# A change to a kernel

A Trainium2 kernel in raw Bass. Each change is traced through the code before it is run; then its result is given, and at the end why.

## The inputs

From the reference program:

~~~python
kernel_name = 'mk_xattn_ffn_d2_seqx_r8_12bbb5'
~~~

The reference program's inputs, by name, type and shape:

~~~text
x: float32 [4, 512, 128]
ctx_1024: float32 [4, 32, 128]
L0_xattn_ln_m_g: float32 [128]
L0_xattn_ln_m_b: float32 [128]
L0_xattn_ln_l_g: float32 [128]
L0_xattn_ln_l_b: float32 [128]
L0_xattn_Wq: float32 [128, 1024]
L0_xattn_Wkv: float32 [128, 2048]
L0_xattn_Wout: float32 [1024, 128]
L0_ffn_router_w: float32 [128, 8]
L0_ffn_router_b: float32 [8]
L0_ffn_w1: float32 [8, 128, 1024]
L0_ffn_w2: float32 [8, 512, 128]
L1_xattn_w_q: float32 [128, 128]
L1_xattn_w_kv: float32 [128, 16]
L1_xattn_w_concat: float32 [128, 128]
L1_ffn_Wr: float32 [128, 8]
L1_ffn_Wg: float32 [8, 128, 256]
L1_ffn_Wu: float32 [8, 128, 256]
L1_ffn_Wd: float32 [8, 256, 128]
~~~

## The kernel

This version passes the check below. Parts that the changes do not touch are left out, as marked.

~~~python
from contextlib import ExitStack
import concourse.bass as bass
from concourse import mybir
F32 = mybir.dt.float32
F32R = mybir.dt.float32r
I32 = mybir.dt.int32
U32 = mybir.dt.uint32
ALU = mybir.AluOpType
ACT = mybir.ActivationFunctionType
AX = mybir.AxisListType
P = 128
BANK = 512
EPS = 1e-5
class Steps:
    def __init__(self, sem, names):
        self.sem, self.names = sem, names
    def at(self, run, name):
        return self.sem, run * len(self.names) + self.names.index(name) + 1
def rounds(background, order, steps, lanes):
    for _ in range(steps):
        for job in background[:lanes]:
            try:
                name = next(job)
            except StopIteration:
                background.remove(job)
                continue
            if name is not None:
                order.append(name)
def build(nc, x, ctx, lnm_g, lnm_b, lnl_g, lnl_b, Wq, Wkv, Wout, rw, rb, w1, w2, cq, ckv, cc, Wr, Wg, Wu, Wd, out):
    B, S, D = x.shape
    M = ctx.shape[1]
    INNER = Wq.shape[1]
    DH = 64
    H = INNER // DH
    E = rw.shape[1]
    F_B = w2.shape[1]
    F_D = Wd.shape[1]
    HC = 16
    DC = D // HC
    TPB = S // P
    NT = B * TPB
    KT = S // P
    TOPS_OF = TPB + 1
    PAIRS = H // 2
    N = B * S
    ROW = D + 2
    TILES_B = (N - E) // P + E
    TILES_D = (2 * N - E) // P + E
    KNOWN = [(B - 1, B), (2, 3, B)]
    FIRST = [(0, *(-(-((w + 1) * k * S - E * (P - 1)) // P) - w for k in KNOWN[w][:-1])) for w in range(2)]
    EARLY = [FIRST[0][1], FIRST[1][1]]
    LAG = (1, 2)
    GROUP = 4
    RING = 12
    OTS = GROUP + 2
    ALL = B * PAIRS
    assert D == P and B * M == P and S == BANK and HC * M == BANK
    with ExitStack() as stack:
        def sb(name, *shape, dt=F32):
            return stack.enter_context(nc.sbuf_tensor(name, [P, *shape], dt))
        def sem(name):
            return stack.enter_context(nc.semaphore(name))
        X = sb("X", NT, D)
        NRM = sb("NRM", TPB, ROW)
        WC = sb("WC", 4, D)
        WKREP = WC[:, 3, :]
        CTX, CTXN, CT = (WC[:, i, :] for i in range(3))
        STATS = sb("STATS", B, TPB, 6)
        MV = sb("MV", B, TPB, 2)
        RSTD = sb("RSTD", B, TPB)
        NMR = sb("NMR", B, TPB)
        MINUS_HALF = sb("MINUS_HALF", TPB)
        IDENT = sb("IDENT", P)
        ONES = sb("ONES", P)
        GAINS = sb("GAINS", 4)
        GROWS = WC[0:4, 3, :]
        XT = sb("XT", S)
        CTH = sb("CTH", P, dt=F32R)
        CTL = sb("CTL", P, dt=F32R)
        CTRAW = sb("CTRAW", P)
        WOUT = sb("WOUT", PAIRS, D)
        KCH = sb("KCH", PAIRS, P, dt=F32R)
        KCF = sb("KCF", PAIRS, P)
        TOPS = sb("TOPS", TPB, 2, 2)
        TOPT = sb("TOPT", P)
        OWN_TILE = sb("OWN_TILE", TPB)
        MINUS = sb("MINUS", P, dt=F32R)
        with ExitStack() as queries:
            QF = queries.enter_context(nc.sbuf_tensor("QF", [P, GROUP, S], F32))
            TOPROW = queries.enter_context(nc.sbuf_tensor("TOPROW", [P, GROUP, S], F32R))
        BIG = sb("BIG", 3, KT * INNER)
        V = BIG[:, 1:3, :].rearrange("p k (t n) -> p k t n", t=KT)
        VC = sb("VC", B, PAIRS // GROUP, P)
        PT = sb("PT", 4, KT, S)
        PTT = PT[:, :, :, :].rearrange("p a k n -> p (a k n)").rearrange("p (r t h n) -> p r t h n", r=2, t=KT, h=2)
        PTC = sb("PTC", 2, 2, S)
        WA = PT[:, 0:2, :, :].rearrange("p a k n -> p (a k n)")[:, 0:3 * INNER]
        PSUMS = sb("PSUMS", 2, 2, S)
        ROWS_F = sb("ROWS_F", GROUP + 1, 32)
        REC = sb("REC", S)
        RECS = sb("RECS", S, dt=F32R)
        SPREAD_F = PT[:, 2, 0, :].rearrange("p (a n) -> p a n", a=GROUP)
        MINUS_F = PT[:, 2, 1, 0:P]
        SPREAD = sb("SPREAD", GROUP, P, dt=F32R)
        OT = sb("OT", OTS, S)
        RW = sb("RW", 2, E)
        RB = sb("RB", E)
        RBT = RB[:, :].unsqueeze(1).broadcast_to([P, TPB, E])
        TIE = sb("TIE", TPB, E)
        ROUT = sb("ROUT", 2, 6, TPB, E)
        RSM = sb("RSM", 2, 8, TPB)
        PLACE = sb("PLACE", 2, 3, TPB, E)
        SLOT = sb("SLOT", 2, 2, TPB, dt=I32)
        RUN = sb("RUN", 2, NT + 1, E)
        LOWER = sb("LOWER", P)
        TOKEN = sb("TOKEN", 2 * NT)
        EMPTY = sb("EMPTY", ROW)
        LIST_ROWS = [E * N + TILES_B * P, E * N + TILES_D * P]
        NUMBERS = [sb(f"NUMBERS_{w}", LIST_ROWS[i] // P, dt=I32)[:, :] for i, w in enumerate("bd")]
        LIN = sb("LIN", E * NT)
        INCL = sb("INCL", E, E)
        TAB = sb("TAB", 4, E)
        ROW_OF = sb("ROW_OF", TILES_D, dt=I32)
        DONE = sb("DONE", E)
        NEXT = sb("NEXT", E)
        LINB = sb("LINB", TILES_D)
        W_OF = sb("W_OF", TILES_D, dt=I32)
        KREP = PT[:, 1, 0, 0:P]
        VREP = sb("VREP", B, DC)
        with ExitStack() as first:
            def sb1(name, *shape):
                return first.enter_context(nc.sbuf_tensor(name, [P, *shape], F32R))
            WH = sb1("WH", 3, INNER)
            WL = sb1("WL", 3, INNER)
            XTH = sb1("XTH", 2, S)
            XTL = sb1("XTL", 2, S)
            QH = sb1("QH", 2, S)
            QL = sb1("QL", 2, S)
            KH = sb1("KH", 2, S)
            KL = sb1("KL", 2, S)
        W2ALL = sb("W2ALL", E * F_B)
        SIL = sb("SIL", 3, BANK)
        XGT = sb("XGT", 3, P)
        XG = sb("XG", RING, ROW)
        PASSED = sb("PASSED", TILES_D, E)
        SHIFT = sb("SHIFT", TILES_D, E)
        HAS = sb("HAS", E, NT)
        TAB8 = sb("TAB8", E, E)
        LINROW = sb("LINROW", 2, TILES_D)
        WS = sb("WS", 4, BANK)
        YS = sb("YS", 8, P)
        CMASK = sb("CMASK", HC)
        CMASK4 = sb("CMASK4", 4)
        CTREP = PT[:, 0, 2, :].rearrange("p (b c k) -> p b c k", b=B, c=4)
        C_BUFS = PTC[:, :, :, :].rearrange("p a b n -> p (a b n)")
        KBD = C_BUFS[:, 0:B * P].rearrange("p (b h k) -> p b h k", b=B, h=4)
        TOPC = C_BUFS[:, BANK:2 * BANK].rearrange("p (t c n) -> p t c n", t=TPB, c=4)
        TOPROWC = C_BUFS[:, 2 * BANK:3 * BANK]
        MINUSC = C_BUFS[:, 3 * BANK:3 * BANK + P]
        VBD = C_BUFS[:, 3 * BANK + P:3 * BANK + P + B * 32].rearrange("p (b n) -> p b n", b=B)
        SUMBD = C_BUFS[:, 3 * BANK + P + B * 32:3 * BANK + P + (B + 1) * 32]
        PSUM = stack.enter_context(nc.psum_tensor("PSUM", [P, 8, BANK], F32))
        W1G, W1U = BIG[:, 0, :], BIG[:, 1, :]
        WGUALL = BIG[:, 0, :]
        WDALL = BIG[:, 1, 0:E * 2 * F_D]
        INTS = [PSUMS[:, 0, i, 0:E * NT].bitcast(I32) for i in range(2)]
        TOKEN_INTS = PSUMS[:, 0, 0, E * NT:E * NT + NT].bitcast(I32)
        NORMS = [BIG[:, 2, i * TPB * ROW:(i + 1) * TPB * ROW] for i in range(2 * B - 1)]
        NORM = [NORMS[b].rearrange("p (t n) -> p t n", t=TPB) for b in range(B)]
        NORM2 = [NORMS[B + b].rearrange("p (t n) -> p t n", t=TPB) for b in range(B - 1)] + [NRM[:, :, :]]
        FEAT = [OT[:, b, :] for b in range(B)]
        QT = [NORMS[b][:, 0:S] for b in range(B)]
        OC = PSUMS[:, :, 0, :]
        def dram(name, rows, width):
            return nc.dram_tensor(name, [rows, width], F32, kind="Internal").ap()
        LIST = [dram("lists_b", E * N + TILES_B * P, ROW), dram("lists_d", E * N + TILES_D * P, ROW)]
        RES = [dram("results_b", N + LIST_ROWS[0], D), dram("results_d", 2 * N + LIST_ROWS[1], D)]
# ... lines 178 to 190 left out
        CONST = Steps(sem("consts"), ["ident0", "ident", "half", "ones", "empty", "numbers", "topt", "minus0", "rows0", "spread0",
# ... lines 192 to 199 left out
        RUN_OF = {name: i for i, name in enumerate(runs)}
        LN = Steps(sem("ln"), ["stats", "aggr"])
        LNP = Steps(sem("ln_pool"), ["eps", "less", "rstd", "bias"])
        s_nrm = sem("normed")
        LNB = [Steps(sem(f"ln_{b}"), ["stats", "aggr"]) for b in range(B)]
        LNBP = [Steps(sem(f"ln_pool_{b}"), ["eps", "less", "rstd", "bias"]) for b in range(B)]
# ... lines 206 to 210 left out
        TURN_OF = {name: i + 1 for i, name in enumerate(turns)}
        s_tr = sem("lane_turned")
        CTD = Steps(sem("ctx_dve"), ["ct", "low", "raw"])
        s_cth = sem("ctx_high")
        XTD = Steps(sem("features_dve"), ["feat", "low"])
# ... lines 216 to 218 left out
        s_spread = sem("spread")
        s_kc, s_kch, s_kcf = sem("context_keys"), sem("context_keys_high"), sem("context_keys_kept")
        s_vctx, s_vc = sem("v_ctx"), sem("v_ctx_kept")
        s_vp, s_v = sem("values"), sem("values_kept")
        s_qk, s_qkh, s_qkl = sem("queries_keys"), sem("qk_high"), sem("qk_low")
        s_top, s_max, s_comb = sem("top_scores"), sem("half_max"), sem("row_max")
        s_topt, s_toprow = sem("max_turned"), sem("max_rows")
        s_sc, s_exp = sem("scores"), sem("exps")
        s_ps = sem("key_tiles_added")
        s_pv, s_ot = sem("pv"), sem("ot_kept")
# ... lines 229 to 242 left out
        TABLES = Steps(sem("tables"), ["has", "used", "mul", "shift", "incl", "incl2", "passed", "moved", "row", "row_of",
                                       "exp", "w_of"])
        EARLY_TABLES = Steps(sem("early_tables"), ["has", "used", "mul", "shift", "incl", "incl2", "passed", "moved", "row",
                                                   "row_of", "exp", "w_of", "done", "next", "base"])
        MID_TABLES = Steps(sem("mid_tables"), EARLY_TABLES.names)
# ... lines 248 to 252 left out
        CMASKS = Steps(sem("masks"), ["one", "from", "head", "topc", "minus0", "minus1", "minus2", "minus3", "minus4"])
        CD = Steps(sem("kv_dve"), ["wk", "ctrep", "krep", "vrep", "mask4"])
        CP = Steps(sem("kv_pe"), ["k", "v"])
        s_kb, s_vb = sem("kb"), sem("vb")
        s_taken = [sem("taken_b"), sem("taken_d")]
        CPP = [Steps(sem(f"c_pe{b}"), ["turn", "q", "top", "topturn", "scores", "sums", "pv", "made"]) for b in range(B)]
        CPA = [Steps(sem(f"c_act{b}"), ["feat", "q", "toprow", "exp0", "exp1"]) for b in range(B)]
        CPD = [Steps(sem(f"c_dve{b}"), ["top0", "top1", "rec", "normed"]) for b in range(B)]
        s_cadd = sem("c_added")
        TAKES_BANKS = {"values", "context_values", "qk", "top", "max_turn", "scores", "context_scores", "context_sums", "spread", "out", "a_turn", "r0_turn", "r0_logits", "r0_run"}
        ITERATION = (
            "E A B PC CA0 C CA1 O0 ADD CS V qk p0 p1 t0 s0 t1 p2 t2 D s1 t3 p3 t4 P0 P2 s2 s3 rows mt O1 OUT "
            "O2 O3").split()
        beside = [{} for _ in range(ALL + 1)]
        def put(i, at, name, a):
            beside[i].setdefault(at, []).append((name, a))
        for g in range(2 * B):
            put(GROUP * g + GROUP - 1, "CS", "context_scores", g)
# ... lines 271 to 302 left out
                put(i + 6, "B", "r0_logits", b - 1)
                put(i + 6, "C", "r0_top", b - 1)
                put(i + 7, "A", "r0_hot", b - 1)
                put(i + 7, "D", "r0_run", b - 1)
        first_top = [("top", (0, c)) for c in range(TOPS_OF)]
        order = [("qk", 0), ("context_keys", 1)] + first_top[0:2] + [("values", (0, 0))] + first_top[2:4] + [("values", (0, 1))]
        order += first_top[4:] + [("max_turn", 0), ("context_kept", 1), ("counters", 0)]
        instead = [[("values", (0, 2))], [], [("values", (0, 3))], [("context_values", 0), ("spread_rounded", 0)]]
        for i in range(ALL):
            for at in ITERATION:
                if at[0] == "s":
                    order.append(("scores", (i, int(at[1]))))
                elif at in ("qk", "mt") and i + 1 < ALL:
                    order.append(("qk" if at == "qk" else "max_turn", i + 1))
                elif at[0] == "t" and i + 1 < ALL:
                    order.append(("top", (i + 1, int(at[1]))))
                elif at[0] == "p":
                    order += [("pv", (i - 1, int(at[1])))] if i else instead[int(at[1])]
                elif at == "rows" and i and i % 2 == 0:
                    order.append(("rows", i - 1))
                else:
                    order += beside[i].get(at, [])
        last = 2 * B - 1
        for at in ITERATION:
# ... lines 327 to 340 left out
        order_a, place, out_at, sums_at = [], 0, {}, {}
# ... lines 342 to 355 left out
        SCORED = {step: i + 1 for i, step in enumerate(scored)}
        def scores_of(i):
            return SCORED["scores", (i, KT - 1)]
        def context_of(g):
            return SCORED["context_scores", g]
        order_c = [(step.rstrip("0123"), int(step[-1])) for step in (
# ... lines 362 to 368 left out
        def rows_done(which, b):
            return s_sent[which][b % 2], 16 * TPB * (which + 1) * (b // 2 + 1)
        def over_e(v):
            return v.unsqueeze(2).broadcast_to([P, TPB, E])
        def stage(which):
            FF, tiles = (F_B, TILES_B) if which == 0 else (F_D, TILES_D)
            return FF, tiles, 0 if which == 0 else TILES_B
        HIDT = WS
        def tables_of(which, j):
            level = FIRST[which].index(j)
            steps = (EARLY_TABLES, MID_TABLES)[level] if level < len(FIRST[which]) - 1 else TABLES
            return steps, which if steps is not MID_TABLES else 0
        def table_made(which, j, name):
            steps, run = tables_of(which, j)
            return steps.at(run, name)
        def tile_banks(which, j):
            if which == 0:
                return (3 if j == 1 else 7, (2, 0)[j % 2], (6, 5)[j % 2]) if j < EARLY[0] else (6 + j % 2, (2, 0)[j % 2], 4 + j % 2)
            return (6, 5)[j] if j < 2 else 7, j % 3, (6, 3)[j % 2], 4 + j % 2
        def fetched(g):
            return s_x[g % 8], 16 * (g // 8 + 1)
        def scattered(g):
            return s_y[g % 8], 16 * (g // 8 + 1)
# ... lines 392 to 430 left out
            def gates_of(first, end):
                sp.dma_start(W1G.rearrange("p (e n) -> p e n", e=E)[:, first:end, :],
                             w1[first:end, :, 0:F_B].rearrange("e p n -> p e n")).then_inc(ld_w1, 16)
# ... lines 434 to 547 left out
            def send(which, b, rows, parts):
                for k, t in parts:
                    pool.indirect_dma_start(
                        LIST[which], bass.IndirectOffsetOnAxis(ap=SLOT[:, b % 2, k, t:t + 1].bitcast(U32), axis=0),
                        rows[k][:, t, :], None).then_inc(s_sent[which][b % 2], 16)
            def scatter(which, j):
                g = stage(which)[2] + j
                pool.wait_ge(s_ysc, g + 1)
                pool.indirect_dma_start(
                    RES[which], bass.IndirectOffsetOnAxis(ap=XG[:, g % RING, D:D + 1].bitcast(U32), axis=0),
                    YS[:, g % 8, :], None).then_inc(s_y[g % 8], 16)
# ... lines 559 to 627 left out
        def scalar_program(act):
            def normalise(run, j, src, dst, n, made=LNP, normed=s_nrm):
                act.wait_ge(*made.at(run, "bias"))
                for t in range(n):
                    last = act.activation(dst(t), src(t), ACT.Identity, scale=RSTD[:, j, t:t + 1], bias=NMR[:, j, t:t + 1])
                last.then_inc(normed, 1)
            def x_of(b):
                return lambda t: X[:, b * TPB + t, :]
            def nrm(t):
                return NRM[:, t, 0:D]
            normalise(RUN_OF["ctx"], 1, lambda t: CTX, lambda t: CTXN, 1)
            def round_weights(w, ld):
                act.wait_ge(ld, 16)
                act.activation(WH[:, w, :], WA[:, w * INNER:(w + 1) * INNER], ACT.Copy).then_inc(s_wh, 1)
            def round_context_keys(part):
                act.wait_ge(s_kc, part + 1)
                act.activation(KCH[:, part * GROUP:(part + 1) * GROUP, :].rearrange("p n m -> p (n m)"), PSUM[:, 7 - part, :],
                               ACT.Copy).then_inc(s_kch, 1)
            def keep_weights(j):
                if j in (0, EARLY[0]):
                    act.wait_ge(*(TABLES if j else EARLY_TABLES).at(0, "w_of"))
                if j == 0:
                    act.wait_ge(ld_w1, 48)
                if j >= 2:
                    act.wait_ge(s_gu, j - 1)
                at = act.value_load(W_OF[0:1, j:j + 1], min_val=0, max_val=(E - 1) * BANK)
                act.activation(WS[:, 2 * (j % 2):2 * (j % 2) + 2, :], BIG[:, 0:2, bass.ds(at, BANK)], ACT.Copy).then_inc(s_ws, 1)
            def silu(which, j):
                FF, n_tiles, before = stage(which)
                g = before + j
                act.wait_ge(s_gu, g + 1)
                if which == 0 and j >= 3 or which == 1 and j < 3:
                    act.wait_ge(s_dn, g - 2)
                act.activation(SIL[:, g % 3, 0:FF], PSUM[:, tile_banks(which, j)[1], 0:FF], ACT.Silu).then_inc(s_sil, 1)
            def keep_hidden(j):
                g = TILES_B + j
                act.wait_ge(s_th, j + 1)
                act.activation(HIDT[:, j % 4, 0:F_D], PSUM[:, tile_banks(1, j)[3], 0:F_D], ACT.Copy).then_inc(s_ht, 1)
            def experts(which, first):
                n_tiles = stage(which)[1]
                if which == 0:
                    keep_weights(first)
                    keep_weights(first + 1)
                for j in range(first, n_tiles + which):
                    if j < n_tiles:
                        silu(which, j)
                    if which == 0 and j + 2 < n_tiles:
                        keep_weights(j + 2)
                    if which == 1 and j > first:
                        keep_hidden(j - 1)
            round_weights(1, ld_wk)
            act.wait_ge(*CTD.at(0, "ct"))
            act.activation(CTH[:, :], CT, ACT.Copy).then_inc(s_cth, 1)
            round_weights(0, ld_wq)
            normalise(RUN_OF["a", 0], 0, x_of(0), nrm, TPB)
            def split_features(b):
                k = b % 2
                act.wait_ge(*XTD.at(b, "feat"))
                if b >= 2:
                    act.wait_ge(s_qk, (b - 1) * PAIRS)
                    act.wait_ge(s_vp, (b - 1) * KT)
                act.activation(XTH[:, k, :], XT[:, :], ACT.Copy).then_inc(s_xth, 1)
            round_context_keys(0)
            split_features(0)
            round_weights(2, ld_wv)
            act.wait_ge(*CONST.at(0, "minus2"))
            act.activation(MINUS[:, :], MINUS_F, ACT.Copy).then_inc(s_const_r, 1)
            for name, a, place, banks in order_a:
                if name == "values":
# ... lines 697 to 700 left out
                    act.activation(V[:, b % 2, kt, :].rearrange("p (a n) -> p a n", a=2), PSUM[:, place:place + 2, :],
                                   ACT.Copy).then_inc(s_v, 1)
                elif name == "context_values":
                    act.wait_ge(s_vctx, 1)
                    act.activation(VC[:, :, :, :].rearrange("p (a b) g n -> p a (b g n)", a=2), PSUM[:, place:place + 2, :],
                                   ACT.Copy).then_inc(s_vc, 1)
                elif name == "context_keys":
                    round_context_keys(a)
                elif name == "spread_rounded":
                    act.wait_ge(*CONST.at(0, "spread"))
                    act.activation(SPREAD[:, :, :], SPREAD_F, ACT.Copy).then_inc(s_const_r, 1)
                elif name == "qk":
                    act.wait_ge(s_qk, a + 1)
                    if a >= 2:
                        act.wait_ge(s_sc, scores_of(a - 2))
                    act.activation(QH[:, a % 2, :], PSUM[:, place, :], ACT.Copy).then_inc(s_qkh, 1)
                    act.activation(KH[:, a % 2, :], PSUM[:, place + 1, :], ACT.Copy).then_inc(s_qkh, 1)
                    if a >= GROUP:
                        act.wait_ge(s_sc, context_of(a // GROUP - 1))
                    act.activation(QF[:, a % GROUP, :], PSUM[:, place, :], ACT.Copy).then_inc(s_qkh, 1)
                elif name == "max_turn":
                    act.wait_ge(s_topt, a + 1)
                    if a >= GROUP:
                        act.wait_ge(s_sc, context_of(a // GROUP - 1))
                    if a == 0:
                        act.wait_ge(*CONST.at(0, "own"))
                    for t in range(TPB):
                        last = act.activation(TOPROW[:, a % GROUP, t * P:(t + 1) * P], PSUM[:, place, 0:P], ACT.Copy,
                                              scale=OWN_TILE[:, t:t + 1])
                    last.then_inc(s_toprow, 1)
                elif name == "scores":
                    i, kt = a
                    act.wait_ge(s_sc, SCORED[name, a])
                    if i >= 2 and kt == 0:
                        act.wait_ge(s_pv, i - 1)
                        act.wait_ge(s_ps, 3 * (i - 1))
                    if i < 2 and kt == 0:
                        act.wait_ge(s_wl, 3)
                    if i == 1 and kt == 0:
                        act.wait_ge(s_const_r, 2)
                    act.activation(PTT[:, i % 2, kt], PSUM[:, place:place + 2, :], ACT.Exp, scale=DH ** -0.5).then_inc(s_exp, 1)
                elif name == "context_scores":
                    act.wait_ge(s_sc, context_of(a))
                    if a >= 2:
                        act.wait_ge(s_bc, 4 * (a - 2) + 2)
                        act.wait_ge(s_rows, GROUP // 2 * (a - 1))
                    act.activation(PTC[:, a % 2], PSUM[:, place:place + 2, :], ACT.Exp, scale=DH ** -0.5).then_inc(s_exp, 1)
                elif name == "pv" and a[1] == KT - 1:
                    i = a[0]
                    act.wait_ge(s_pv, i + 1)
                    if i >= OTS:
                        act.wait_ge(s_out, (i - OTS) // GROUP + 1)
                    act.activation(OT[:, i % OTS, :], PSUM[:, 6, :], ACT.Copy).then_inc(s_ot, 1)
                elif name == "one_over" and a[1] == 0:
                    g = a[0]
                    act.wait_ge(s_rows, GROUP // 2 * (g + 1))
                    if g:
                        act.wait_ge(s_recl, g)
                    act.activation(REC[0:64, :], PSUM[0:64, 7, :], ACT.Copy).then_inc(s_half, 1)
                elif name == "one_over" and a[1] == 3:
                    g = a[0]
                    act.wait_ge(s_rec, 4 * (g + 1))
                    if g:
                        act.wait_ge(s_bc, 4 * g)
                    act.activation(RECS[0:64, :], REC[0:64, :], ACT.Copy).then_inc(s_rech, 1)
                elif name == "a_split":
                    split_features(a)
# ... lines 768 to 785 left out
            for name, a in order_c:
                if name == "c_norm":
                    normalise(0, a, x_of(a), lambda t: NORM[a][:, t, 0:D], TPB, LNBP[a], s_nrmb[a])
                elif name == "c_feat":
                    act.wait_ge(*CPP[a].at(0, "turn"))
                    act.activation(FEAT[a], PSUM[:, 6, :], ACT.Copy).then_inc(CPA[a].sem, 1)
                elif name == "c_q":
                    act.wait_ge(*CPP[a].at(0, "q"))
                    act.activation(QT[a], PSUM[:, 6, :], ACT.Copy).then_inc(CPA[a].sem, 1)
                elif name == "c_topturn":
                    act.wait_ge(*CPP[a].at(0, "topturn"))
                    if a:
                        act.wait_ge(*CPP[a - 1].at(0, "scores"))
                    act.activation(TOPROWC, PSUM[:, 6, :], ACT.Copy).then_inc(CPA[a].sem, 1)
                elif name == "c_scores":
                    act.wait_ge(*CPP[a].at(0, "scores"))
                    if a >= 2:
                        act.wait_ge(*CPP[a - 2].at(0, "pv"))
                    for k in range(2):
                        act.activation(PT[:, 2 + a % 2, 2 * k:2 * k + 2, :], PSUM[:, 2 * k:2 * k + 2, :], ACT.Exp,
                                       scale=DC ** -0.5).then_inc(CPA[a].sem, 1)
                elif name == "r_norm":
                    normalise(1, a, x_of(a), lambda t: NORM[a][:, t, 0:D], TPB, LNBP[a], s_nrmb[a])
                elif name == "r_turn":
                    act.wait_ge(*RP1[a].at(0, "turn"))
                    act.activation(FEAT[a], PSUM[:, 7, :], ACT.Copy).then_inc(RA1[a].sem, 1)
                    act.wait_ge(s_nrmb[a], 2)
                    act.activation(NORM2[a][:, :, 0:D], NORM[a][:, :, 0:D], ACT.Copy)
                    act.wait_ge(s_jp, 1)
                    act.activation(NORM[a][:, :, D].bitcast(I32), TOKEN[:, a * TPB:(a + 1) * TPB], ACT.Copy)
                    act.activation(NORM2[a][:, :, D].bitcast(I32), TOKEN[:, NT + a * TPB:NT + (a + 1) * TPB], ACT.Copy).then_inc(s_copied, 1)
                elif name == "r_rest":
                    act.wait_ge(*RD1[a].at(0, "diff"))
                    act.activation(RSM[:, a % 2, 3], RSM[:, a % 2, 2], ACT.Exp).then_inc(RA1[a].sem, 1)
            experts(1, 0)
        def vector_program(dve):
            def x_of(b):
                return lambda t: X[:, b * TPB + t, :]
            def features(b, bank):
                dve.wait_ge(s_tr, TURN_OF["a", b])
                dve.wait_ge(s_gk, 1)
                if b > 0:
                    dve.wait_ge(s_xth, b)
                    dve.wait_ge(*XTD.at(b - 1, "low"))
                if b > 2:
                    dve.wait_ge(*RP0.at(b - 3, "logits"))
                dve.tensor_scalar(XT[:, :], PSUM[:, bank, :], GAINS[:, 0:1], GAINS[:, 1:2], ALU.mult, ALU.add).then_inc(XTD.sem, 1)
            def split_features(b):
                k = b % 2
                dve.wait_ge(s_xth, b + 1)
                dve.wait_ge(*XTD.at(b, "feat"))
                dve.tensor_tensor(XTL[:, k, :], XT[:, :], XTH[:, k, :].bitcast(F32), ALU.subtract).then_inc(XTD.sem, 1)
            def mean_and_variance(run, j, src, n, lane=LN, normed=s_nrm):
                if run:
                    dve.wait_ge(normed, run)
                for t in range(n):
                    last = dve.bn_stats(STATS[:, j, t, :], src(t))
                last.then_inc(lane.sem, 1)
                dve.wait_ge(*lane.at(run, "stats"))
                for t in range(n):
                    last = dve.bn_aggr(MV[:, j, t, :], STATS[:, j, t, :])
                last.then_inc(lane.sem, 1)
# ... lines 848 to 853 left out
            def rest_of_weights(w, nth):
                dve.wait_ge(s_wh, nth)
                dve.tensor_tensor(WL[:, w, :], WA[:, w * INNER:(w + 1) * INNER], WH[:, w, :].bitcast(F32), ALU.subtract).then_inc(s_wl, 1)
            def keep_context_keys(part):
                dve.wait_ge(s_kch, part + 1)
                dve.tensor_copy(KCF[:, part * GROUP:(part + 1) * GROUP, :].rearrange("p n m -> p (n m)"),
                                PSUM[:, 7 - part, :]).then_inc(s_kcf, 1)
# ... lines 861 to 892 left out
                def after(name):
                    dve.wait_ge(*steps.at(run, name))
                def tell(i):
                    i.then_inc(steps.sem, 1)
# ... lines 897 to 962 left out
            def add_to_x(b, bank, made, added, before):
                xb = X[:, b * TPB:(b + 1) * TPB, :]
                dve.wait_ge(*made)
                if before:
                    dve.wait_ge(*before)
                dve.tensor_tensor(xb, xb, PSUM[:, bank, :].rearrange("p (t n) -> p t n", t=TPB), ALU.add).then_inc(added, 1)
# ... lines 969 to 979 left out
                def after(name):
                    dve.wait_ge(*steps.at(run, name))
                def tell(i):
                    i.then_inc(steps.sem, 1)
# ... lines 984 to 1044 left out
            TABLE_PARTS = ("used", "shift", "passed", "moved", "rows", "columns")
            LATER_PARTS = [(1, part) for part in (*TABLE_PARTS, "base")] + [(2, part) for part in TABLE_PARTS]
            def keep_x(which, j):
                g = stage(which)[2] + j
                dve.wait_ge(s_tx, g + 1)
                if g >= 3 and (which == 0 or j < 3):
                    dve.wait_ge(s_gu, g - 2)
                dve.tensor_copy(XGT[:, g % 3, :], PSUM[:, tile_banks(which, j)[0], 0:P]).then_inc(s_xt, 1)
            def gated(which, j):
                FF, n_tiles, before = stage(which)
                bank = tile_banks(which, j)[1]
                up = PSUM[:, bank + 1, :] if FF == BANK else PSUM[:, bank, FF:2 * FF]
                sl = SIL[:, (before + j) % 3, 0:FF]
                dve.wait_ge(s_sil, before + j + 1)
                dve.tensor_tensor(sl, sl, up, ALU.mult).then_inc(s_hid, 1)
            def scaled(which, j):
                g = stage(which)[2] + j
                dve.wait_ge(s_dn, g + 1)
                if g >= 8:
                    dve.wait_ge(*scattered(g - 8))
                dve.tensor_scalar(YS[:, g % 8, :], PSUM[:, tile_banks(which, j)[2], 0:D], XG[:, g % RING, D + 1:D + 2], None,
                                  ALU.mult).then_inc(s_ysc, 1)
            def experts(which, first):
                n_tiles = stage(which)[1]
# ... lines 1069 to 1079 left out
            for name, a, place, banks in order_a:
# ... lines 1081 to 1099 left out
                    if c < TPB:
                        dve.tensor_reduce(TOPS[:, c, 0, :], PSUM[:, place:place + 2, :], AX.X, ALU.max).then_inc(s_max, 1)
                    else:
                        dve.tensor_reduce(TOPS[:, :, 1, :].rearrange("p t h -> p h t"),
                                          PSUM[:, place:place + 2, 0:TPB * M].rearrange("p h (t n) -> p h t n", t=TPB),
                                          AX.X, ALU.max).then_inc(s_max, 1)
                elif name == "max_turn":
                    dve.wait_ge(s_max, TOPS_OF * (a + 1))
                    if a:
                        dve.wait_ge(s_topt, a)
                    else:
                        dve.wait_ge(*CONST.at(0, "topt"))
                    dve.tensor_reduce(TOPT[:, :].rearrange("p (h n) -> p n h", h=2)[:, 0:TPB, :],
                                      TOPS[:, :, :, :].rearrange("p t a h -> p t h a"), AX.X, ALU.max).then_inc(s_comb, 1)
                elif name == "one_over":
                    g, c = a
                    cols = slice(c * P, (c + 1) * P)
                    if c == 0:
                        dve.wait_ge(s_half, g + 1)
                        dve.tensor_tensor(REC[0:64, :], REC[0:64, :], PSUM[64:128, 7, :], ALU.add).then_inc(s_sums, 1)
                        dve.wait_ge(s_sums, g + 1)
# ... lines 1121 to 1127 left out
                elif name == "spread":
                    dve.wait_ge(s_bc, 4 * (a // GROUP) + 3 + a % GROUP // 2)
                    dve.wait_ge(s_on, 4 * (a // GROUP) + 2)
                    ot = OT[:, a % OTS:a % OTS + 2, :]
                    dve.tensor_tensor(ot, ot, PSUM[:, place:place + 2, :], ALU.mult).then_inc(s_on, 1)
                elif name == "context_add":
                    g, half = a
                    pair = GROUP * g + 2 * half
                    dve.wait_ge(s_bc, 4 * g + half + 1)
                    dve.wait_ge(s_ot, pair + 2)
                    ot = OT[:, pair % OTS:pair % OTS + 2, :]
                    dve.tensor_tensor(ot, ot, PSUM[:, sums_at[a]:sums_at[a] + 2, :], ALU.add).then_inc(s_on, 1)
# ... lines 1140 to 1171 left out
                elif name == "kv_copies":
                    dve.wait_ge(ld_c, 48)
                    dve.tensor_copy(WKREP.rearrange("p (h d) -> p h d", h=HC),
                                    WC[:, 2, 0:DC].unsqueeze(1).broadcast_to([P, HC, DC])).then_inc(CD.sem, 1)
                    dve.wait_ge(s_pv, ALL - 1)
                    dve.wait_ge(s_ps, 3 * (ALL - 1))
                    dve.wait_ge(*CTD.at(0, "raw"))
                    dve.tensor_copy(CTREP[:, :, :, :], CTRAW[:, :].rearrange("p (b k) -> p b k", b=B).unsqueeze(2).broadcast_to(
# ... lines 1180 to 1187 left out
            def take_back(which, k, b):
                xb = X[:, b * TPB:(b + 1) * TPB, :]
                dve.wait_ge(s_back[k][b], 32 if which == 1 and k == 0 else 16)
                if k:
                    dve.wait_ge(s_taken[which], b + 1)
                else:
                    dve.wait_ge(*((s_add, 2 * (b + 1)) if which == 0 else (s_cadd, b + 1)))
                dve.tensor_tensor(xb, xb, PT[:, 2 * k, b, :].rearrange("p (t n) -> p t n", t=TPB), ALU.add).then_inc(s_taken[which], 1)
            for name, a in order_c:
# ... lines 1197 to 1200 left out
                elif name == "c_top":
                    dve.wait_ge(*CPP[a].at(0, "top"))
                    if a:
                        dve.wait_ge(*CPP[a - 1].at(0, "topturn"))
# ... lines 1205 to 1239 left out
        def tensor_program(pe):
            free = {i: None for i in range(8)}
            def claim(*banks):
                for bank in banks:
                    if free[bank]:
                        pe.wait_ge(*free[bank])
            def release(banks, by):
                for bank in banks:
                    free[bank] = by
            def turned(bank, src, n, done):
                claim(bank)
                for t in range(n):
                    last = pe.transpose(PSUM[:, bank, t * P:(t + 1) * P], src(t), IDENT[:, :])
                last.then_inc(done, 1)
            def three(dst, aH, aL, bH, bL):
                pe.matmul(dst, aH, bH, start=True, stop=False)
                pe.matmul(dst, aH, bL, start=False, stop=False)
                return pe.matmul(dst, aL, bH, start=False, stop=True)
            def keep_busy(bank, n):
                claim(bank)
                for _ in range(n):
                    pe.matmul(PSUM[:, bank, :], MINUS[:, :], SPREAD[:, :, :], start=True, stop=True)
            column = [{}, {}]
            def read_column(which, j):
                column[which][j] = pe.value_load(W_OF[0:1, j:j + 1], min_val=0, max_val=(E - 1) * BANK)
            def turn_x(which, j):
                g = stage(which)[2] + j
                bank = tile_banks(which, j)[0]
                pe.wait_ge(*fetched(g))
                claim(bank)
                if j in FIRST[which]:
                    pe.wait_ge(*table_made(which, j, "w_of"))
                    read_column(which, j)
                pe.transpose(PSUM[:, bank, 0:P], XG[:, g % RING, 0:D], IDENT[:, :]).then_inc(s_tx, 1)
                free[bank] = s_xt, g + 1
# ... lines 1275 to 1297 left out
            def turn_h(j):
                g = TILES_B + j
                bank = tile_banks(1, j)[3]
                pe.wait_ge(s_hid, g + 1)
                if j < 2:
                    claim(bank)
                for f in range(F_D // P):
                    last = pe.transpose(PSUM[:, bank, f * P:(f + 1) * P], SIL[:, g % 3, f * P:(f + 1) * P], IDENT[:, :])
                last.then_inc(s_th, 1)
                free[bank] = s_ht, j + 1
# ... lines 1308 to 1336 left out
            pe.wait_ge(ld_g, 64)
            pe.transpose(PSUM[:, 4, 0:4], GROWS, IDENT[0:4, 0:4]).then_inc(s_gt, 1)
            free[4] = s_gk, 1
            pe.wait_ge(s_nrm, RUN_OF["ctx"] + 1)
# ... lines 1341 to 1345 left out
            def turn_nrm(run, bank, free_by):
                pe.wait_ge(s_nrm, run + 1)
                turned(bank, lambda t: NRM[:, t, 0:D], TPB, s_tr)
                free[bank] = free_by
            def context_keys(part):
                claim(7 - part)
                for pr in range(part * GROUP, (part + 1) * GROUP):
                    c = slice(pr * P, (pr + 1) * P)
                    last = three(PSUM[:, 7 - part, pr % GROUP * P:(pr % GROUP + 1) * P], WH[:, 1, c], WL[:, 1, c], CTH[:, :], CTL[:, :])
                last.then_inc(s_kc, 1)
                free[7 - part] = s_kcf, part + 1
# ... lines 1357 to 1361 left out
            for name, a, place, banks in order_a:
# ... lines 1363 to 1417 left out
                                last = pe.matmul(PSUM[:, place + h, t * M:(t + 1) * M], QH[r, i % 2, t * P:(t + 1) * P],
                                                 KCH[r, pr, b * M:(b + 1) * M], start=True, stop=True)
                    last.then_inc(s_top, 1)
                    release(mine, (s_max, TOPS_OF * i + c + 1))
                elif name == "max_turn":
                    pe.wait_ge(s_comb, a + 1)
                    pe.transpose(PSUM[:, place, 0:P], TOPT[:, :], IDENT[:, :]).then_inc(s_topt, 1)
                    release(mine, (s_toprow, a + 1))
                elif name == "scores":
                    i, kt = a
                    k, pr = i % 2, i % PAIRS
                    if kt == 0:
                        pe.wait_ge(s_qkl, 2 * i + 2)
                        if i == 0:
                            pe.wait_ge(s_const_r, 1)
                    for step in range(4):
                        if (kt, step) == (0, 3):
                            pe.wait_ge(s_toprow, i + 1)
                        for h in range(2):
                            r = slice(DH * h, DH * h + DH)
# ... lines 1438 to 1440 left out
                            last = pe.matmul(PSUM[:, place + h, :], lhs, rhs, start=step == 0, stop=step == 3)
                    last.then_inc(s_sc, 1)
                    release(mine, (s_exp, SCORED[name, a]))
                elif name == "context_scores":
# ... lines 1445 to 1449 left out
                    for step in range(2):
                        if step:
                            pe.wait_ge(s_toprow, GROUP * (a + 1))
                        for p in range(GROUP):
                            for h in range(2):
# ... lines 1455 to 1457 left out
                                last = pe.matmul(PSUM[p * M:(p + 1) * M, place + h, :], lhs, rhs, start=step == 0, stop=step == 1)
                    last.then_inc(s_sc, 1)
                    release(mine, (s_exp, context_of(a)))
                elif name == "pv":
                    i, kt = a
                    b, pr = divmod(i, PAIRS)
                    if kt == 0:
                        pe.wait_ge(s_exp, scores_of(i))
                        pe.wait_ge(s_v, (b + 1) * KT)
                        if i:
                            free[6] = s_ot, i
                        claim(6)
                    for h in range(2):
                        cols = slice((2 * pr + h) * DH, (2 * pr + h + 1) * DH)
                        last = pe.matmul(PSUM[DH * h:DH * h + DH, 6, :], V[:, b % 2, kt, cols], PTT[:, i % 2, kt, h, :],
                                         start=kt == 0, stop=kt == KT - 1)
                    if kt == KT - 1:
                        last.then_inc(s_pv, 1)
                        free[6] = s_ot, i + 1
                elif name == "context_sums":
                    g, half = a
                    b = g // 2
                    if half == 0:
                        pe.wait_ge(s_exp, context_of(g))
                    if g == 0:
                        pe.wait_ge(s_vc, 1)
# ... lines 1484 to 1491 left out
                elif name == "rows":
                    g, p = divmod(a, GROUP)
                    pe.wait_ge(s_ps, 3 * (a + 1) if a < ALL - 1 else 3 * a + 1)
                    if p == 1:
                        claim(7)
# ... lines 1497 to 1501 left out
                    if p == GROUP - 1:
                        pe.wait_ge(s_exp, context_of(g))
                        for h in range(2):
                            last = pe.matmul(PSUM[32 * h:32 * h + 32, 7, :], ROWS_F[:, GROUP, :], PTC[:, g % 2, h, :],
# ... lines 1506 to 1657 left out
            def _(eng):
                sync_program(eng)
            @block.gpsimd
            def _(eng):
                pool_program(eng)
            @block.scalar
            def _(eng):
                scalar_program(eng)
            @block.vector
            def _(eng):
                vector_program(eng)
            @block.tensor
            def _(eng):
                tensor_program(eng)
_INS = ['x', 'ctx_1024', 'L0_xattn_ln_m_g', 'L0_xattn_ln_m_b', 'L0_xattn_ln_l_g', 'L0_xattn_ln_l_b', 'L0_xattn_Wq',
        'L0_xattn_Wkv', 'L0_xattn_Wout', 'L0_ffn_router_w', 'L0_ffn_router_b', 'L0_ffn_w1', 'L0_ffn_w2', 'L1_xattn_w_q',
        'L1_xattn_w_kv', 'L1_xattn_w_concat', 'L1_ffn_Wr', 'L1_ffn_Wg', 'L1_ffn_Wu', 'L1_ffn_Wd']
def kernel(**inputs):
# ... lines 1676 to 1681 left out
    for name in _INS:
        a = _np.ascontiguousarray(inputs[name])
        arrays[f"in_{name}"] = a
        args.append(nc.dram_tensor(f"in_{name}", a.shape, _mybir.dt.from_np(a.dtype), kind="ExternalInput").ap())
    shape = _np.shape(inputs["x"])
    args.append(nc.dram_tensor("out_x", shape, _mybir.dt.float32, kind="ExternalOutput").ap())
# ... lines 1688 to 1690 left out
~~~

## The check

Each version is built for the chip and then run in the instruction-level simulator with its race detector on. The run must end, and the outputs must be finite and agree with the reference within bounds. A version can fail by a data race, a semaphore race, a deadlock, NaN or inf, wrong values, a read of memory that it has not written, or a refusal by the build. The simulator fills memory that was never written with NaN and refuses most reads of bytes that still belong to an earlier tile.

## Change 1, to the kernel above

~~~diff
--- before.py
+++ after.py
@@ -259,9 +259,9 @@
         CPA = [Steps(sem(f"c_act{b}"), ["feat", "q", "toprow", "exp0", "exp1"]) for b in range(B)]
         CPD = [Steps(sem(f"c_dve{b}"), ["top0", "top1", "rec", "normed"]) for b in range(B)]
         s_cadd = sem("c_added")
-        TAKES_BANKS = {"values", "context_values", "qk", "top", "max_turn", "scores", "context_scores", "context_sums", "spread", "out", "a_turn", "r0_turn", "r0_logits", "r0_run"}
+        TAKES_BANKS = {"values", "context_values", "qk", "top", "scores", "context_scores", "context_sums", "spread", "out", "a_turn", "r0_turn", "r0_logits", "r0_run"}
         ITERATION = (
-            "E A B PC CA0 C CA1 O0 ADD CS V qk p0 p1 t0 s0 t1 p2 t2 D s1 t3 p3 t4 P0 P2 s2 s3 rows mt O1 OUT "
+            "E A B PC CA0 C CA1 O0 ADD CS V qk p0 p1 t0 s0 t1 p2 t2 D s1 t3 p3 t4 rm P0 P2 s2 s3 rows mt O1 OUT "
             "O2 O3").split()
         beside = [{} for _ in range(ALL + 1)]
         def put(i, at, name, a):
@@ -306,14 +306,14 @@
                 put(i + 7, "D", "r0_run", b - 1)
         first_top = [("top", (0, c)) for c in range(TOPS_OF)]
         order = [("qk", 0), ("context_keys", 1)] + first_top[0:2] + [("values", (0, 0))] + first_top[2:4] + [("values", (0, 1))]
-        order += first_top[4:] + [("max_turn", 0), ("context_kept", 1), ("counters", 0)]
+        order += first_top[4:] + [("row_max", 0), ("max_turn", 0), ("context_kept", 1), ("counters", 0)]
         instead = [[("values", (0, 2))], [], [("values", (0, 3))], [("context_values", 0), ("spread_rounded", 0)]]
         for i in range(ALL):
             for at in ITERATION:
                 if at[0] == "s":
                     order.append(("scores", (i, int(at[1]))))
-                elif at in ("qk", "mt") and i + 1 < ALL:
-                    order.append(("qk" if at == "qk" else "max_turn", i + 1))
+                elif at in ("qk", "rm", "mt") and i + 1 < ALL:
+                    order.append(({"qk": "qk", "rm": "row_max", "mt": "max_turn"}[at], i + 1))
                 elif at[0] == "t" and i + 1 < ALL:
                     order.append(("top", (i + 1, int(at[1]))))
                 elif at[0] == "p":
@@ -718,16 +718,6 @@
                     if a >= GROUP:
                         act.wait_ge(s_sc, context_of(a // GROUP - 1))
                     act.activation(QF[:, a % GROUP, :], PSUM[:, place, :], ACT.Copy).then_inc(s_qkh, 1)
-                elif name == "max_turn":
-                    act.wait_ge(s_topt, a + 1)
-                    if a >= GROUP:
-                        act.wait_ge(s_sc, context_of(a // GROUP - 1))
-                    if a == 0:
-                        act.wait_ge(*CONST.at(0, "own"))
-                    for t in range(TPB):
-                        last = act.activation(TOPROW[:, a % GROUP, t * P:(t + 1) * P], PSUM[:, place, 0:P], ACT.Copy,
-                                              scale=OWN_TILE[:, t:t + 1])
-                    last.then_inc(s_toprow, 1)
                 elif name == "scores":
                     i, kt = a
                     act.wait_ge(s_sc, SCORED[name, a])
@@ -1103,7 +1093,7 @@
                         dve.tensor_reduce(TOPS[:, :, 1, :].rearrange("p t h -> p h t"),
                                           PSUM[:, place:place + 2, 0:TPB * M].rearrange("p h (t n) -> p h t n", t=TPB),
                                           AX.X, ALU.max).then_inc(s_max, 1)
-                elif name == "max_turn":
+                elif name == "row_max":
                     dve.wait_ge(s_max, TOPS_OF * (a + 1))
                     if a:
                         dve.wait_ge(s_topt, a)
@@ -1111,6 +1101,15 @@
                         dve.wait_ge(*CONST.at(0, "topt"))
                     dve.tensor_reduce(TOPT[:, :].rearrange("p (h n) -> p n h", h=2)[:, 0:TPB, :],
                                       TOPS[:, :, :, :].rearrange("p t a h -> p t h a"), AX.X, ALU.max).then_inc(s_comb, 1)
+                elif name == "max_turn":
+                    dve.wait_ge(s_topt, a + 1)
+                    if a == 0:
+                        dve.wait_ge(*CONST.at(0, "own"))
+                    if a >= GROUP:
+                        dve.wait_ge(s_sc, context_of(a // GROUP - 1))
+                    dve.tensor_tensor(TOPROW[:, a % GROUP, :].rearrange("p (t n) -> p t n", t=TPB),
+                                      PSUM[:, 6, 0:P].unsqueeze(1).broadcast_to([P, TPB, P]),
+                                      OWN_TILE[:, :].unsqueeze(2).broadcast_to([P, TPB, P]), ALU.mult).then_inc(s_toprow, 1)
                 elif name == "one_over":
                     g, c = a
                     cols = slice(c * P, (c + 1) * P)
@@ -1421,8 +1420,9 @@
                     release(mine, (s_max, TOPS_OF * i + c + 1))
                 elif name == "max_turn":
                     pe.wait_ge(s_comb, a + 1)
-                    pe.transpose(PSUM[:, place, 0:P], TOPT[:, :], IDENT[:, :]).then_inc(s_topt, 1)
-                    release(mine, (s_toprow, a + 1))
+                    claim(6)
+                    pe.transpose(PSUM[:, 6, 0:P], TOPT[:, :], IDENT[:, :]).then_inc(s_topt, 1)
+                    free[6] = s_toprow, a + 1
                 elif name == "scores":
                     i, kt = a
                     k, pr = i % 2, i % PAIRS
@@ -1464,8 +1464,6 @@
                     if kt == 0:
                         pe.wait_ge(s_exp, scores_of(i))
                         pe.wait_ge(s_v, (b + 1) * KT)
-                        if i:
-                            free[6] = s_ot, i
                         claim(6)
                     for h in range(2):
                         cols = slice((2 * pr + h) * DH, (2 * pr + h + 1) * DH)
~~~

### Trace

1. The diff, in order.
   - `TAKES_BANKS` loses `"max_turn"`, so the placement loop no longer gives it a bank. `ITERATION` gains `rm` between `t4` and `P0`.
   - The starting order gains `("row_max", 0)` before `("max_turn", 0)`; the loop maps `rm` to `("row_max", i + 1)`.
   - Scalar queue: the `max_turn` branch goes (four Copy activations from `PSUM[:, place, 0:P]` into TOPROW, `s_toprow`).
   - Vector queue: the old `max_turn` reduction into TOPT becomes `row_max`. A new `max_turn` multiplies PSUM bank 6 by OWN_TILE into TOPROW and increments `s_toprow`.
   - Tensor queue: `max_turn` transposes into bank 6 after `claim(6)` and sets `free[6] = s_toprow, a + 1`.
   - Tensor queue, `pv`: `if i: free[6] = s_ot, i` goes.
   - Lines of constants, the placement loop (342 to 355) and parts of the engines' loops are left out.

2. Placement. `max_turn` no longer uses `place` on any queue: tensor and vector name bank 6, and the scalar branch is gone. The remaining names rotate differently, but each still claims and releases what it is given. `row_max` takes no bank. The placement lines themselves are left out, so this rests on the claims that are printed.

3. Order. `rm` starts with neither `s`, `t` nor `p`, so it reaches the new `elif`. At i = 0 it gives `("row_max", 1)` after `t4`, so all five `top` reductions of pair 1 precede it. At i = ALL - 1 the guard fails and `beside` is consulted, which has no `rm` entry in the printed `put` lines. This closes.

4. Legality of the new multiply. Its inputs are `PSUM[:, 6, 0:P]` broadcast to [128, 4, 128] and `OWN_TILE` broadcast to the same shape; the output is TOPROW viewed as [128, 4, 128] in SBUF. Only one tensor input is in PSUM; the Trainium skill's PSUM page allows at most one for a vector instruction. Both inputs start at partition 0. The values are the same products as the activation's `scale=OWN_TILE[:, t:t + 1]`. OWN_TILE is guarded by the moved wait on `"own"` for a = 0. This closes.

5. TOPROW and TOPT reuse. For a = 4, the wait `s_sc >= context_of(0)` came across with the block, so slot 0 is not overwritten before context scores 0 have read it. TOPT is rewritten by `row_max` a only after `s_topt >= a`, which stands in the moved branch. The tensor queue transposes after `s_comb >= a + 1`. These close.

6. Bank 6 in a middle trip, i = 5. `pv` 4 runs at p0 to p3 and ends with `free[6] = s_ot, 5`. Then `mt` gives `max_turn` 6: `claim(6)` waits for `s_ot >= 5`, which the scalar copy of pair 4 gives, and the transpose follows. It sets `free[6] = s_toprow, 7`. At i = 6, `pv` 5 kt = 0 claims bank 6 and waits `s_toprow >= 7`, which is the vector multiply of `max_turn` 6. Is the removed override missed? No: keeping it would have replaced the `s_toprow` entry by `s_ot, 5` and let the matmul run against the vector read. Removing it is necessary here.

7. Last trip. With i = ALL - 1, no `mt` is emitted. The last `pv` then finds `free[6] = s_ot, ALL - 1` from the pair before and claims it, the same value as the removed override gave. This closes.

8. First trip, where bank 6 has another user. `context_keys(part)` uses bank `7 - part`, so part 1 uses bank 6, and it ends with `free[7 - part] = s_kcf, part + 1`, that is `free[6] = s_kcf, 2`. The order is now `("qk", 0), ("context_keys", 1)`, the tops and values, `("row_max", 0), ("max_turn", 0), ("context_kept", 1), ("counters", 0)`. Does anything put another entry into `free[6]` before `max_turn` 0? The names between are `top` and `values`, on placed banks. If one of those were on bank 6, it would itself have to claim `s_kcf >= 2`, and step 9 applies to it just as well: `row_max` 0 needs all five tops. `pv` has not run yet.

9. Who raises `s_kcf` to 2? The only printed increment is in `keep_context_keys(part)` on the vector queue: `dve.tensor_copy(KCF[...], PSUM[:, 7 - part, :]).then_inc(s_kcf, 1)`, one per part. The step that carries part 1 is `("context_kept", 1)`, and it stands after `("max_turn", 0)` in `order`. The line that dispatches this name in the vector loop is left out, but KCF is kept by this function and the name and index match it.

10. The two queues by hand. The tensor queue finishes `top` (0, 4), reaches `max_turn` 0, gets `s_comb >= 1` from `row_max` 0, then executes `claim(6)`: `pe.wait_ge(s_kcf, 2)`. `s_kcf` is at 1, from part 0. The vector queue has done `row_max` 0 and next meets the new `max_turn` 0, whose first line is `dve.wait_ge(s_topt, 1)`. `s_topt` is incremented only by the transpose that the tensor queue has not issued. The vector queue's `context_kept` 1, which would bring `s_kcf` to 2, sits behind that wait in its own program order. So tensor waits for vector and vector waits for tensor.

11. Was there a cycle before? The old vector `max_turn` 0 waited only for `s_max`, `topt`; it reduced into TOPT and went on to `context_kept` 1. The wait for `s_topt` was on the scalar queue, and the transpose was in a placed bank. The scalar queue does not raise `s_kcf`; it only raises `s_kch`, which it does in `context_keys` 1, earlier. So the loop is closed by this change: bank 6 is claimed against a vector step and the vector queue waits for the transpose first.

12. Could timing open it? Both waits are fixed in program order, and the increment needed by each is behind the other's wait. No other printed line increments `s_kcf` or `s_topt`. The stall is the same on every schedule and leaves the scalar queue waiting as well, at its first `scores`, since scores at step 3 need `s_toprow >= 1`.

13. Weighing. Steady-state hand-overs, operand rules and the moved waits hold. The start-up cycle between `claim(6)` on `s_kcf` 2 and `s_topt` 1 is met at the first `max_turn`, before any output. The one reservation is the unprinted dispatch of `context_kept`; the order and the function names leave little room for another reading. The forecast is a deadlock.

Verdict before the run: it deadlocks (chance of passing: 5 in 100).

### Result

The version deadlocked.

~~~text
DeadlockException: Deadlock detected!
simulate(): machine quiescent with 11 timeline(s) still parked — deadlock:
  Core 0: DVE waits for PE, PE waits for DVE.
  Core 0: DVE is stuck at I-3660 (EventSemaphore, just before kernel.py:1110): max_turned (Sem189) is 0 and must be >= 1. PE I-5897 (Matmult, kernel.py:1424) would add 1, but PE is stuck at it; 31 more instructions would add to it.
  Core 0: PE is stuck at I-5897 (Matmult, kernel.py:1424): context_keys_kept (Sem178) is 1 and must be >= 2. DVE I-3663 (TensorCopy, kernel.py:849) would add 1, but comes 2 instructions after I-3660, where DVE is stuck.
  Core 0: PL is stuck at I-1265 (EventSemaphore, just before kernel.py:540): ln (Sem152) is 4 and must be >= 6. DVE I-3674 (BNStats, kernel.py:832) would add 1, but comes 10 instructions after I-3660, where DVE is stuck; 13 more instructions would add to it.
  Core 0: SP is stuck at I-79 (DMACopy, kernel.py:415): v_ctx (Sem179) is 0 and must be >= 1. PE I-5995 (Matmult, kernel.py:1385) would add 1, but comes 85 
~~~

## Trying a fix

Step 10 found this: `max_turned` is 0 and must be 1, while `context_keys_kept` is 1 and must be 2, and DVE I-3663 sits behind I-3660. The repair must put `("context_kept", 1)` ahead of `("max_turn", 0)`; keeping `claim(6)` protects the keys in bank 6.

~~~diff
--- before.py
+++ after.py
@@ -307,5 +307,5 @@
         first_top = [("top", (0, c)) for c in range(TOPS_OF)]
         order = [("qk", 0), ("context_keys", 1)] + first_top[0:2] + [("values", (0, 0))] + first_top[2:4] + [("values", (0, 1))]
-        order += first_top[4:] + [("row_max", 0), ("max_turn", 0), ("context_kept", 1), ("counters", 0)]
+        order += first_top[4:] + [("row_max", 0), ("context_kept", 1), ("max_turn", 0), ("counters", 0)]
         instead = [[("values", (0, 2))], [], [("values", (0, 3))], [("context_values", 0), ("spread_rounded", 0)]]
         for i in range(ALL):
~~~

The copy into KCF waits only for `s_kch >= 2`, which the scalar queue's `context_keys` 1 raises without needing the transpose. `s_kcf` then reaches 2, the transpose runs and `s_topt` reaches 1. A second fault could still show: the vector queue now waits for `"own"`, whose producer is left out, and bank 6 may have an unprinted user. The printed middle and last trips hold, so passing is likely. Chance of passing: 80 in 100.

The patched version passed the check.

The run confirms that moving `("context_kept", 1)` ends the cycle, and neither risk in the forecast showed; it was not run on a chip. The patch cures the fault and keeps the whole change. It gives up no overlap that the change had: `claim(6)` already keeps the transpose, and so the multiply for `max_turn` 0, behind the copy into KCF. "The repair must put" is too strong: another free bank for that first transpose would also break the cycle, though no run tested it.

## Why change 1 failed

Each queue passes its waits in program order, so a release that a claim needs may not stand behind a wait for the claiming step. The rule comes from the code. Before the change the scalar queue took `s_topt` and the transpose had a placed bank, which protected these lines. The Trainium skill's page on debugging hangs lists unsatisfiable semaphore waits as a cause, so a chip would be expected to hang too (not run).

The trace in hindsight. The forecast was right, and step 10 decided it. The patched version passed with only the order of `context_kept` changed.

Step 12 is false in one place: the scalar queue waiting "at its first `scores`". In the printed `ITERATION`, `qk` stands before `s0`, so the scalar queue stops no later than `("qk", 1)`, which waits for `s_qk` at 2 from a tensor step placed after `max_turn` 0. The cycle does not depend on it.

Steps 2 and 8 rested on the unprinted placement lines, and step 9 on the unprinted dispatch of `context_kept`. The message settles steps 8 and 9.

To carry over. When a change gives a step another PSUM bank or moves its reader to another queue, find the release that the step's claim needs, at start-up as well as in the middle trips. Then check that this release does not stand, on its own queue or through another, behind a wait for the step.
